# A change to a kernel

A Trainium2 kernel in raw Bass. Each change is traced through the code before it is run; then its result is given, and at the end why.

## The inputs

From the reference program:

~~~python
kernel_name = 'mk_decoder_postln_d2_seqx_r4_061b62'
~~~

The reference program's inputs, by name, type and shape:

~~~text
x: float32 [8, 256, 256]
ctx_1024: float32 [8, 256, 256]
L0_attn_norm1_w: float32 [256]
L0_attn_norm1_b: float32 [256]
L0_attn_wq: float32 [256, 256]
L0_attn_bq: float32 [256]
L0_attn_wk: float32 [256, 256]
L0_attn_bk: float32 [256]
L0_attn_wv: float32 [256, 256]
L0_attn_bv: float32 [256]
L0_attn_wg: float32 [256, 256]
L0_attn_bg: float32 [256]
L0_attn_wo: float32 [256, 256]
L0_attn_bo: float32 [256]
L0_attn_gn_w: float32 [256]
L0_attn_gn_b: float32 [256]
L0_attn_norm2_w: float32 [256]
L0_attn_norm2_b: float32 [256]
L0_attn_w_in: float32 [256, 1364]
L0_attn_b_in: float32 [1364]
L0_attn_w_out: float32 [682, 256]
L0_attn_b_out: float32 [256]
L0_xattn_w_q: float32 [256, 256]
L0_xattn_b_q: float32 [256]
L0_xattn_w_k: float32 [256, 256]
L0_xattn_b_k: float32 [256]
L0_xattn_w_v: float32 [256, 256]
L0_xattn_b_v: float32 [256]
L0_xattn_w_o: float32 [256, 256]
L0_xattn_b_o: float32 [256]
L0_ffn_W_r: float32 [256, 256]
L0_ffn_W_k: float32 [256, 256]
L0_ffn_W_v: float32 [256, 256]
L0_ffn_mu_r: float32 [256]
L0_ffn_mu_k: float32 [256]
L1_attn_W_qkv: float32 [256, 768]
L1_attn_b_qkv: float32 [768]
L1_attn_W_out: float32 [256, 256]
L1_attn_b_out: float32 [256]
L1_attn_rel_emb_k: float32 [129, 16]
L1_attn_rel_emb_v: float32 [129, 16]
L1_xattn_igate_w: float32 [4, 768]
L1_xattn_igate_b: float32 [4]
L1_xattn_fgate_w: float32 [4, 768]
L1_xattn_fgate_b: float32 [4]
L1_xattn_out_w: float32 [256]
L1_ffn_w_q: float32 [256, 2048]
L1_ffn_bn_gamma: float32 [2048]
L1_ffn_bn_beta: float32 [2048]
L1_ffn_keys: float32 [8, 64, 2, 128]
L1_ffn_down_embed: float32 [4096, 256]
L1_ffn_up_embed: float32 [4096, 256]
~~~

## The kernel

This version passes the check below. Parts that the changes do not touch are left out, as marked.

~~~python
from contextlib import ExitStack
import concourse.bass as bass
from concourse import mybir
import numpy as np
P = 128
BATCHES = 8
SEQ = 256
D = 256
DC = D // P
TT = SEQ // P
HEADS = 16
HD = D // HEADS
GROUPS = 4
HID = 682
HC = 6
# ... lines 16 to 23 left out
AX = mybir.AxisListType
# ... lines 25 to 27 left out
def over(ap, n):
    return ap.unsqueeze(ap.ndim).broadcast_to(list(ap.shape) + [n])
def batch_of(ap, n):
    return ap[bass.ds(n, 1)].rearrange("a (t p) d -> p (a t) d", p=P)
def load_all(engine, sem, pairs):
    for to, what in pairs:
        engine.dma_start(to, what).then_inc(sem, 16)
    return 16 * len(pairs)
def stream_batches(sp, x_in, x_out, xin, yout, x_loaded, x_used, y_ready, stored, nb, also=None):
# ... lines 37 to 55 left out
def tiles(b):
    return b[:].rearrange("p (t d) -> p t d", t=2)
def turn(pe, dst, src, ident):
    for t in range(TT):
        for c in range(DC):
            last = pe.transpose(dst[:, c, t * P:t * P + P], src[:, t, c * P:c * P + P], ident[:])
    return last
def project(pe, dst, wt, src):
    for c in range(DC):
        last = pe.matmul(dst, wt[:, c], src[:, c, :], start=c == 0, stop=c == DC - 1)
    return last
def by_token(pe, dst, src, wt):
    for t in range(TT):
        for c in range(DC):
            last = pe.matmul(dst[:, t, :], src[:, c, t * P:t * P + P], wt[:, c, :],
                             start=c == 0, stop=c == DC - 1)
    return last
ROWS = 32
def place(h):
    g, r = h // 4, h % 4
    return g // 2, g % 2, ROWS * r
def row_stats(dve, src, st, mv, ve):
    for t in range(TT):
        dve.bn_stats(st[:, t, :], src[:, t, :])
    dve.drain()
    for t in range(TT):
        dve.bn_aggr(mv[:, t, :], st[:, t, :])
    dve.drain()
    return dve.tensor_scalar(ve, mv[:, :, 1], LN_EPS, None, ALU.add)
def normalise(dve, out, src, mv, rs):
    return [dve.tensor_scalar(out[:, t, :], src[:, t, :], mv[:, t, 0:1], rs[:, t:t + 1],
                              ALU.subtract, ALU.mult) for t in range(TT)]
def retention_layer(nc, mem, bank, ident_in, x_in, x_out, w, nb):
    def sb(name, shape, dt=F32):
        return mem.enter_context(nc.sbuf_tensor("ret_" + name, [P] + shape, dt))
    def sem(name):
        return nc.alloc_semaphore("ret_" + name)
    def own_keys(b):
        return b.rearrange("p (t s) -> p t s", t=TT)[:, :, 0:P]
    ident = sb("ident", [P])
    wq, wk, wv, wg, wo = (sb(n, [DC, D]) for n in ("wq", "wk", "wv", "wg", "wo"))
# ... lines 97 to 99 left out
    own, bq_own = sb("own", [2]), sb("bq_own", [2, DC])
# ... lines 101 to 103 left out
    bv, bg, bo, gn_w, gn_b, b_out = (rows[:, k, :] for k in range(6))
    half = sb("half", [2])
    xin, xhat, xnT = sb("xin", [2, TT, D]), sb("xhat", [2, TT, D]), sb("xnT", [2, DC, SEQ])
    VW = 32
    qT, kT = sb("qT", [2, 2, DC, SEQ]), sb("kT", [2, DC, SEQ])
    v, gate = sb("v", [2, TT, HEADS, VW]), sb("gate", [2, TT, D])
    rU = sb("rU", [2, GROUPS, SEQ])
    NS = 8
    SCORE_BANKS = (1, 2, 5, 6)
    probs = sb("probs", [NS, 512])
# ... lines 114 to 116 left out
    x_bo, x1, x_x1 = sb("x_bo", [2, TT, D]), sb("x1", [2, TT, D]), sb("x_x1", [2, TT, D])
    x2T, y = xnT, gated
    hT, su, yout = sb("hT", [2, HC, SEQ]), sb("su", [2, SEQ]), sb("yout", [2, TT, D])
    st, mv = sb("st", [2, TT, 6]), sb("mv", [2, TT, 2])
    ve, rs = sb("ve", [2, 2]), sb("rs", [2, 2])
    loaded, x_used = sem("loaded"), sem("x_used")
    rU_ready, rU_turned, v_faded, far_ready = sem("rU_ready"), sem("rU_turned"), sem("v_faded"), sem("far_ready")
    x_loaded = [sem(f"x_loaded{u}") for u in range(2)]
    consts, var1, rstd1, xhat_ready = sem("consts"), sem("var1"), sem("rstd1"), sem("xhat_ready")
    turned, xnT_ready = sem("turned"), sem("xnT_ready")
    q_mm, q_ready, k_mm, k_ready = sem("q_mm"), sem("q_ready"), sem("k_mm"), sem("k_ready")
    v_mm, v_ready, g_mm, g_biased = sem("v_mm"), sem("v_ready"), sem("g_mm"), sem("g_biased")
    gate_ready, s_mm, probs_ready, ret_mm = sem("gate_ready"), sem("s_mm"), sem("probs_ready"), sem("ret_mm")
    cen_ready, sq_ready, gvar, groot = sem("cen_ready"), sem("sq_ready"), sem("gvar"), sem("groot")
    gn_ready, gated_ready, gT_mm, gT_ready = sem("gn_ready"), sem("gated_ready"), sem("gT_mm"), sem("gT_ready")
    xbo_ready, o_mm, x1_ready, xx_ready = sem("xbo_ready"), sem("o_mm"), sem("x1_ready"), sem("xx_ready")
# ... lines 133 to 135 left out
    var3, rstd3, y_ready = sem("var3"), sem("rstd3"), sem("y_ready")
    stored = [sem(f"stored{u}") for u in range(2)]
# ... lines 138 to 140 left out
    with nc.Block() as block:
# ... lines 142 to 147 left out
            def turn_of_sp(i, more):
                if more:
                    for u in range(2):
                        sp.wait_ge(x_used, 2 * i + u + 1)
                        sp.dma_start(xin[:, u], batch_of(x_in, 2 * i + u + 2)).then_inc(x_loaded[u], 16)
                for u in range(2):
                    sp.wait_ge(y_ready, 2 * i + u + 1)
                    sp.dma_start(batch_of(x_out, 2 * i + u), yout[:, u]).then_inc(stored[u], 16)
# ... lines 156 to 337 left out
        def _(pe):
            pe.wait_ge(loaded, 16 * len(loads))
            pe.wait_ge(consts, 1)
            with pe.Fori(0, nb // 2) as i:
# ... lines 342 to 344 left out
                for u in range(2):
# ... lines 346 to 348 left out
                    for wt, b, done in ((wq, 1, q_mm), (wk, 2, k_mm)):
                        for g in range(2):
                            last = project(pe, tiles(bank[4 * u + b])[:, g], wt[:, :, g * P:g * P + P], x)
                        last.then_inc(done, 1)
                    by_token(pe, tiles(bank[4 * u + 3]), x, wv).then_inc(v_mm, 1)
                    by_token(pe, tiles(bank[4 * u]), x, wg).then_inc(g_mm, 1)
                for u in range(2):
                    n = 2 * i + u
                    def scores(g):
                        if g == 0:
                            pe.wait_ge(g_biased, n + 1)
                            pe.wait_ge(q_ready, 2 * i + 2)
                            pe.wait_ge(k_ready, 2 * i + 2)
                        for t in range(TT):
                            for r in range(4):
                                c, par, at = place(4 * g + r)
                                if t == 0 and g >= 1:
                                    pe.wait_ge(far_ready, n * HEADS + 4 * g + r - 3)
                                last = pe.matmul(bank[SCORE_BANKS[r]][:, 256 * t:256 * t + 256 - P * t],
                                                 kT[at:at + ROWS, u, c, t * P:t * P + P],
                                                 qT[at:at + ROWS, u, par, c, t * P:SEQ], start=True, stop=True)
                                if t == TT - 1:
                                    last.then_inc(s_mm, 1)
                    def values(g):
                        if g == 0:
                            pe.wait_ge(v_faded, n + 1)
                        pe.wait_ge(far_ready, n * HEADS + 4 * g + 4)
                        for t in range(TT):
                            for k in range(4):
                                h, j = 4 * g + k, 32 * k
                                r = tiles(bank[4 * u + 3 * (g // 2)])[j:j + VW, g % 2, :]
                                last = pe.matmul(r[:, t * P:256], v[:, u, t, h, :],
                                                 probs[:, h % NS, 256 * t:256 * t + 256 - P * t],
                                                 start=t == 0, stop=t == TT - 1)
                        return last
                    scores(0)
                    for g in range(GROUPS):
                        if g + 1 < GROUPS:
                            scores(g + 1)
                        last = values(g)
                    last.then_inc(ret_mm, 1)
                for u in range(2):
                    pe.wait_ge(rU_ready, 2 * i + u + 1)
                    for t in range(TT):
                        for g in range(GROUPS):
                            last = pe.transpose(bank[4 * u + 1 + t][:, g * P:g * P + P],
                                                rU[:, u, g, t * P:t * P + P], ident[:])
                    last.then_inc(rU_turned, 1)
                for u in range(2):
                    pe.wait_ge(gated_ready, 2 * i + u + 1)
                    turn(pe, tiles(bank[4 * u + 1]), gated[:, u], ident).then_inc(gT_mm, 1)
                for u in range(2):
                    pe.wait_ge(gT_ready, 2 * i + u + 1)
                    by_token(pe, tiles(bank[4 * u + 2]), gT[:, u], wo).then_inc(o_mm, 1)
                for u in range(2):
                    pe.wait_ge(xhat2_ready, 2 * i + u + 1)
                    turn(pe, tiles(bank[4 * u]), xhat[:, u], ident).then_inc(turned2, 1)
                for u in range(2):
                    n = 2 * i + u
                    pe.wait_ge(x2T_ready, n + 1)
                    for c in range(HC):
# ... lines 410 to 412 left out
                        for half_w in range(2):
                            last = project(pe, b[:, half_w, :], w_in[:, :, half_w, c, :], x2T[:, u])
                        last.then_inc(uv_mm, 1)
                for u in range(2):
                    n = 2 * i + u
                    pe.wait_ge(h_ready, n * HC + HC)
                    for t in range(TT):
                        for c in range(HC):
                            last = pe.matmul(tiles(bank[4 * u])[:, t, :], hT[:, u, c, t * P:t * P + P], w_out[:, c, :],
                                      start=c == 0, stop=c == HC - 1)
                    last.then_inc(out_mm, 1)
def cross_attention_layer(nc, mem, bank, ident_in, x_in, x_out, w, nb):
    def sb(name, shape, dt=F32):
# ... lines 426 to 431 stand in the diff
    bq, bk = cols[:, 0:2], cols[:, 2:4]
# ... lines 433 to 498 stand in the diff
            pool.memset(v[:], 1.0)
            pool.wait_ge(loaded, 16 * len(loads))
            pool.tensor_scalar(other[:], own[:], -1.0, 1.0, ALU.mult, ALU.add)
            pool.tensor_scalar(scale_own[:], own[:], SCALE, None, ALU.mult)
            pool.tensor_tensor(bk_own[:], bk.unsqueeze(1).broadcast_to([P, 2, DC]), over(own[:], DC), ALU.mult)
            pool.drain()
# ... lines 505 to 675 stand in the diff
    def sem(name):
        return nc.alloc_semaphore("mix_" + name)
    ident = sb("ident", [P])
    wr, wk, wv = sb("wr", [DC, D]), sb("wk", [DC, D]), sb("wv", [DC, D])
    mu, mu_rest = sb("mu", [4]), sb("mu_rest", [4])
    half = sb("half", [2])
    xin, shifted = sb("xin", [2, TT, D]), sb("shifted", [2, DC, SEQ + 1])
    before, mixed = sb("before", [2, 2, DC, SEQ]), sb("mixed", [2, 2, DC, SEQ])
    r, relu_k, k_act = sb("r", [2, TT, D]), sb("relu_k", [2, DC, SEQ]), sb("k_act", [2, DC, SEQ])
    y, yout = sb("y", [2, TT, D]), sb("yout", [2, TT, D])
    st, mv, ve, rs = sb("st", [2, TT, 6]), sb("mv", [2, TT, 2]), sb("ve", [2, 2]), sb("rs", [2, 2])
    loaded, x_used, consts = sem("loaded"), sem("x_used"), sem("consts")
    x_loaded, stored = [sem(f"x_loaded{u}") for u in range(2)], [sem(f"stored{u}") for u in range(2)]
    turned, xT_ready, before_ready, mixed_ready = (sem("turned"), sem("xT_ready"), sem("before_ready"),
                                                   sem("mixed_ready"))
    r_mm, r_ready, k_mm, relu_ready, k_act_ready = (sem("r_mm"), sem("r_ready"), sem("k_mm"),
                                                    sem("relu_ready"), sem("k_act_ready"))
    v_mm, var, rstd, y_ready = sem("v_mm"), sem("var"), sem("rstd"), sem("y_ready")
    loads = [(ident[:], ident_in), (mu[:], w["mu"]), (wr[:], w["wr"]), (wk[:], w["wk"]), (wv[:], w["wv"])]
    with nc.Block() as block:
        @block.sync
        def _(sp):
            load_all(sp, loaded, loads)
            stream_batches(sp, x_in, x_out, xin, yout, x_loaded, x_used, y_ready, stored, nb)
        @block.gpsimd
        def _(pool):
            pool.memset(half[:], -0.5)
            pool.memset(shifted[:], 0.0)
            pool.drain()
            pool.wait_ge(loaded, 16 * len(loads))
            pool.tensor_scalar(mu_rest[:], mu[:], -1.0, 1.0, ALU.mult, ALU.add).then_inc(consts, 1)
            with pool.Fori(0, nb // 2) as i:
                for u in range(2):
                    pool.wait_ge(var, 2 * i + u + 1)
                    pool.tensor_tensor(rs[:, u], ve[:, u], half[:], ALU.pow).then_inc(rstd, 1)
        @block.scalar
        def _(act):
            act.wait_ge(loaded, 16 * len(loads))
            act.wait_ge(consts, 1)
            with act.Fori(0, nb // 2) as i:
                for u in range(2):
                    act.wait_ge(turned, 2 * i + u + 1)
                    nc.scalar.activation(shifted[:, u, :, 1:SEQ + 1], tiles(bank[4 * u]), ACT.Copy)\
                        .then_inc(xT_ready, 1)
                for u in range(2):
                    act.wait_ge(xT_ready, 2 * i + u + 1)
                    for k in range(2):
                        for c in range(DC):
                            last = nc.scalar.activation(before[:, u, k, c, :], shifted[:, u, c, 0:SEQ], ACT.Copy,
                                                        scale=mu_rest[:, 2 * k + c:2 * k + c + 1])
                    last.then_inc(before_ready, 1)
                for u in range(2):
                    act.wait_ge(k_mm, 2 * i + u + 1)
# ... lines 729 to 732 left out
        def _(dve):
            dve.wait_ge(loaded, 16 * len(loads))
            with dve.Fori(0, nb // 2) as i:
# ... lines 736 to 748 left out
                for u in range(2):
                    dve.wait_ge(r_ready, 2 * i + u + 1)
                    dve.wait_ge(v_mm, 2 * i + u + 1)
                    dve.tensor_tensor(y[:, u], tiles(bank[4 * u + 3]), r[:, u], ALU.mult)
                    dve.drain()
                    dve.tensor_tensor(y[:, u], y[:, u], xin[:, u], ALU.add).then_inc(x_used, 1)
                    dve.drain()
                    row_stats(dve, y[:, u], st[:, u], mv[:, u], ve[:, u]).then_inc(var, 1)
# ... lines 757 to 761 left out
        def _(pe):
# ... lines 763 to 776 left out
def relative_attention_layer(nc, mem, bank, ident_in, x_in, x_out, w, nb):
    def sb(name, shape, dt=F32):
        return mem.enter_context(nc.sbuf_tensor("rel_" + name, [P] + shape, dt))
    def sem(name):
        return nc.alloc_semaphore("rel_" + name)
    SCALE = HD ** -0.5
# ... lines 783 to 786 left out
    WIDE = 640
    VW = 32
    UNITS = GROUPS * nb
    PW = 2 * ROW
    ident = sb("ident", [P])
    wq, wk, wv, wo = (sb(n, [DC, D]) for n in ("wq", "wk", "wv", "wo"))
    cols, bo = sb("cols", [8]), sb("bo", [D])
    bq, bk, bv, far_v = cols[:, 0:2], cols[:, 2:4], cols[:, 4:6], cols[:, 6:8]
    own, minus_own, bq_own = sb("own", [2]), sb("minus_own", [2]), sb("bq_own", [2, DC])
# ... lines 796 to 798 left out
    XS = 6
    xin, xT = sb("xin", [XS, TT, D]), sb("xT", [2, DC, SEQ])
    qT, kT, v = sb("qT", [2, 2, DC, SEQ]), sb("kT", [2, DC, SEQ]), sb("v", [3, TT, HEADS, VW])
    qr = sb("qr", [2, 2, ROW, 2])
    bias = sb("bias", [2, TT, 2, SEQ, 2])
    summed, low = sb("summed", [4, TT, SEQ]), sb("low", [4, TT])
    probs, pT = sb("probs", [2, 2, WIDE, 2]), sb("pT", [3, 4, TT, SEQ])
    by_dist, wT = sb("by_dist", [3, TT, 2, NEAR + 1, 2]), sb("wT", [2, 2, 2, SEQ])
    oU, rsum = sb("oU", [2, GROUPS, SEQ]), sb("rsum", [TT, HEADS])
    o, oT, yout = sb("o", [2, TT, D]), sb("oT", [2, DC, SEQ]), sb("yout", [2, TT, D])
    half = sb("half", [2])
    st, mv, ve, rs = sb("st", [2, TT, 6]), sb("mv", [2, TT, 2]), sb("ve", [2, 2]), sb("rs", [2, 2])
    qr_rows = [nc.dram_tensor(f"rel_qr_rows{k}", (P, 2, PW), F32, kind="Internal").ap() for k in range(2)]
    p_rows = [nc.dram_tensor(f"rel_p_rows{k}", (P, 2, PW), F32, kind="Internal").ap() for k in range(2)]
    loaded, consts, const_mm, const_ready = sem("loaded"), sem("consts"), sem("const_mm"), sem("const_ready")
    x_loaded, stored = [sem(f"x_loaded{k}") for k in range(XS)], [sem(f"stored{k}") for k in range(2)]
    turned, xT_ready, q_mm, k_mm, v_mm = sem("turned"), sem("xT_ready"), sem("q_mm"), sem("k_mm"), sem("v_mm")
    q_ready, k_ready, v_ready, xbo_ready = sem("q_ready"), sem("k_ready"), sem("v_ready"), sem("xbo_ready")
    qr_mm, qr_act, qr_dve = sem("qr_mm"), sem("qr_act"), sem("qr_dve")
    qr_saved, bias_loaded = [sem(f"qr_saved{k}") for k in range(2)], [sem(f"bias_loaded{k}") for k in range(2)]
    s_mm, summed_ready, probs_ready = sem("s_mm"), sem("summed_ready"), sem("probs_ready")
    p_saved, dist_loaded = [sem(f"p_saved{k}") for k in range(2)], [sem(f"dist_loaded{k}") for k in range(3)]
    far_ready, pT_mm, pT_act, pT_dve = sem("far_ready"), sem("pT_mm"), sem("pT_act"), sem("pT_dve")
    wT_mm, wT_dve, wT_act, values_mm, oU_ready = (sem("wT_mm"), sem("wT_dve"), sem("wT_act"), sem("values_mm"),
                                                  sem("oU_ready"))
    oU_turned, o_ready, o_turned, oT_ready, o_mm = (sem("oU_turned"), sem("o_ready"), sem("o_turned"),
                                                    sem("oT_ready"), sem("o_mm"))
    x_used, var, rstd, y_ready = sem("x_used"), sem("var"), sem("rstd"), sem("y_ready")
# ... lines 827 to 836 left out
    STEPS = range(-6, UNITS + 6)
    def unit(k):
        return k if 0 <= k < UNITS else None
    def batch(k):
        return k // GROUPS if k % GROUPS == 0 and 0 <= k // GROUPS < nb else None
# ... lines 842 to 847 left out
    def values_of(s):
        return unit(s - 2)
    def x_turn_of(s):
        return batch(s + 6)
# ... lines 852 to 855 left out
    def o_turn_of(s):
        return batch(s - 7)
    def out_of(s):
        return batch(s - 8)
    def head(U, r):
        return (U // GROUPS,) + place(4 * (U % GROUPS) + r)
# ... lines 862 to 1172 left out
            def values(U):
                b, g = U // GROUPS, U % GROUPS
                pe.wait_ge(v_ready, b + 1)
                pe.wait_ge(pT_act, 2 * U + 2)
                pe.wait_ge(pT_dve, 2 * U + 2)
                if U >= 1:
                    pe.wait_ge(oU_ready, U)
                acc = tiles(bank[7])[:, U % 2]
                for c in range(TT):
                    for r in range(4):
                        pe.matmul(acc[VW * r:VW * r + VW], v[:, b % 3, c, 4 * g + r, :], pT[:, U % 3, r, c, :],
                                  start=c == 0, stop=False)
                pe.wait_ge(wT_dve, U + 1)
                pe.wait_ge(wT_act, U + 1)
                for t in range(TT):
                    for r in range(4):
                        last = pe.matmul(acc[VW * r:VW * r + VW, t * P:t * P + P], band_v[:, t],
                                         wT[:, U % 2, r // 2, r % 2, t * P:t * P + P], start=False, stop=t == TT - 1)
                last.then_inc(values_mm, 1)
# ... lines 1192 to 1242 left out
def mlstm_layer(nc, mem, bank, ident_in, x_in, x_out, w, nb):
    NH, DH = 4, 64
    def sb(name, shape, dt=F32, rows=P):
        return mem.enter_context(nc.sbuf_tensor("mls_" + name, [rows] + shape, dt))
    def sem(name):
        return nc.alloc_semaphore("mls_" + name)
    ident, mask, minus = sb("ident", [P]), sb("mask", [384]), sb("minus", [NH, P], rows=NH)
    w_gate, w_ctx = sb("w_gate", [3, DC, 2, NH]), sb("w_ctx", [DC, 2, NH])
    b_gate, out_w, scale = sb("b_gate", [2], rows=NH), sb("out_w", [D]), sb("scale", [D])
    half, ones = sb("half", [TT * NH]), sb("ones", [SEQ], rows=NH)
    xin, cin, cT, xT = sb("xin", [2, TT, D]), sb("cin", [2, TT, D]), sb("cT", [2, DC, SEQ]), sb("xT", [2, DC, SEQ])
# ... lines 1254 to 1263 left out
    y, yout = sb("y", [2, TT, D]), sb("yout", [2, TT, D])
    st, mv, ve, rs = sb("st", [2, TT, 6]), sb("mv", [2, TT, 2]), sb("ve", [2, 2]), sb("rs", [2, 2])
    loaded, consts = sem("loaded"), sem("consts")
    x_loaded, c_loaded = [sem(f"x_loaded{u}") for u in range(2)], [sem(f"c_loaded{u}") for u in range(2)]
    stored = [sem(f"stored{u}") for u in range(2)]
    turned, xT_ready, v_ready, ig_mm, fg_mm = (sem("turned"), sem("xT_ready"), sem("v_ready"), sem("ig_mm"),
                                               sem("fg_mm"))
# ... lines 1271 to 1276 left out
    hvar, hrstd, hn_ready, out_ready, var, rstd, y_ready = (sem("hvar"), sem("hrstd"), sem("hn_ready"),
                                                            sem("out_ready"), sem("var"), sem("rstd"), sem("y_ready"))
# ... lines 1279 to 1281 left out
    def context(n):
        return w["contextT"][bass.ds(n, 1)].rearrange("a (c p) s -> p (a c) s", p=P)
# ... lines 1284 to 1503 left out
def peer_layer(nc, mem, bank, ident_in, x_in, x_out, w, nb):
    PH, KD, NK, TOP = 8, 128, 64, 8
    BLOCKS = 2 * PH
# ... lines 1507 to 1510 left out
    def sb(name, shape, dt=F32, c=mem):
        return c.enter_context(nc.sbuf_tensor("per_" + name, [P] + shape, dt))
    def sem(name):
        return nc.alloc_semaphore("per_" + name)
    ident, ones, half = sb("ident", [P]), sb("ones", [P]), sb("half", [BLOCKS])
    down, up = sb("down", [DC, COLS, P]), sb("up", [COLS, D])
    w_sim, b_sim, neg_mean = sb("w_sim", [DC, BLOCKS * NK]), sb("b_sim", [BLOCKS * NK]), sb("neg_mean", [DC])
    loaded, consts, tables_loaded = sem("loaded"), sem("consts"), sem("tables_loaded")
    x_loaded = [sem(f"x_loaded{u}") for u in range(2)]
# ... lines 1520 to 1522 left out
        wq, wqT = sb("wq", [DC, BLOCKS, P], c=pre), sb("wqT", [BLOCKS, D], c=pre)
# ... lines 1524 to 1636 left out
    xin = sb("xin", [2, TT, D])
    xT, xcT = sb("xT", [2, DC, SEQ]), sb("xcT", [2, DC, SEQ])
# ... lines 1639 to 1653 left out
    yout = sb("yout", [2, TT, D])
    st, mv, ve, rs = sb("st", [2, TT, 6]), sb("mv", [2, TT, 2]), sb("ve", [2, 2]), sb("rs", [2, 2])
    x_read, x_used, iotas = [sem(f"x_read{u}") for u in range(2)], sem("x_used"), sem("iotas")
    stored = [sem(f"stored{u}") for u in range(2)]
# ... lines 1658 to 2033 left out
~~~

## The check

Each version is built for the chip and then run in the instruction-level simulator with its race detector on. The run must end, and the outputs must be finite and agree with the reference within bounds. A version can fail by a data race, a semaphore race, a deadlock, NaN or inf, wrong values, a read of memory that it has not written, or a refusal by the build. The simulator fills memory that was never written with NaN and refuses most reads of bytes that still belong to an earlier tile.

## Change 1, to the kernel above

~~~diff
--- before.py
+++ after.py
@@ -426,6 +426,11 @@
         return mem.enter_context(nc.sbuf_tensor("xat_" + name, [P] + shape, dt))
     def sem(name):
         return nc.alloc_semaphore("xat_" + name)
+    SCALE = HD ** -0.5
+    VW = 32
+    XS = 6
+    RING = 6
+    UNITS = GROUPS * nb
     ident = sb("ident", [P])
     wq, wk, wv, wo = (sb(n, [DC, D]) for n in ("wq", "wk", "wv", "wo"))
     cols, rows = sb("cols", [4]), sb("rows", [2, D])
@@ -433,66 +438,93 @@
     bv, bo = rows[:, 0, :], rows[:, 1, :]
     own, other, scale_own = sb("own", [2]), sb("other", [2]), sb("scale_own", [2])
     bq_own, bk_own = sb("bq_own", [2, DC]), sb("bk_own", [2, DC])
-    SCALE = HD ** -0.5
-    VW = 32
     half = sb("half", [2])
-    xin, cT, xT = sb("xin", [2, TT, D]), sb("cT", [2, DC, SEQ]), sb("xT", [2, DC, SEQ])
-    qT, kT = sb("qT", [2, 2, DC, SEQ]), sb("kT", [2, 2, DC, SEQ])
-    v = sb("v", [2, TT, HEADS, VW])
+    xin, cT, xT = sb("xin", [XS, TT, D]), sb("cT", [2, DC, SEQ]), sb("xT", [2, DC, SEQ])
+    qT, kT = sb("qT", [3, 2, DC, SEQ]), sb("kT", [3, 2, DC, SEQ])
+    v = sb("v", [3, TT, HEADS, VW])
     mx, nmxT = sb("mx", [2, TT, HEADS]), sb("nmxT", [2, SEQ])
-    NS = 8
-    SCORE_BANKS = (1, 2, 5, 6)
-    probs = sb("probs", [NS, TT, SEQ])
-    oU, rsum = sb("oU", [2, GROUPS, SEQ]), sb("rsum", [2, TT, HEADS])
+    probs = sb("probs", [2, 4, TT, SEQ])
+    oU, rsum = sb("oU", [2, GROUPS, SEQ]), sb("rsum", [TT, HEADS])
     o, oT = sb("o", [2, TT, D]), sb("oT", [2, DC, SEQ])
-    x_bo, y, yout = sb("x_bo", [2, TT, D]), sb("y", [2, TT, D]), sb("yout", [2, TT, D])
+    yout = sb("yout", [2, TT, D])
     st, mv, ve, rs = sb("st", [2, TT, 6]), sb("mv", [2, TT, 2]), sb("ve", [2, 2]), sb("rs", [2, 2])
-    loaded, x_used, consts = sem("loaded"), sem("x_used"), sem("consts")
-    x_loaded, c_loaded = [sem(f"x_loaded{u}") for u in range(2)], [sem(f"c_loaded{u}") for u in range(2)]
+    loaded, consts = sem("loaded"), sem("consts")
+    x_loaded, c_loaded = [sem(f"x_loaded{k}") for k in range(XS)], [sem(f"c_loaded{u}") for u in range(2)]
     stored = [sem(f"stored{u}") for u in range(2)]
     nmx_placed = [sem(f"nmx_placed{u}") for u in range(2)]
     turned, xT_ready, q_mm, k_mm, v_mm = sem("turned"), sem("xT_ready"), sem("q_mm"), sem("k_mm"), sem("v_mm")
     q_ready, k_ready, v_ready = sem("q_ready"), sem("k_ready"), sem("v_ready")
     sq_mm, max_taken, mx_turned, nmxT_ready = sem("sq_mm"), sem("max_taken"), sem("mx_turned"), sem("nmxT_ready")
-    sk_mm, probs_ready, values_done, oU_ready, oU_turned = (sem("sk_mm"), sem("probs_ready"), sem("values_done"),
-                                                            sem("oU_ready"), sem("oU_turned"))
+    sk_mm, probs_ready, values_mm, oU_ready, oU_turned = (sem("sk_mm"), sem("probs_ready"), sem("values_mm"),
+                                                          sem("oU_ready"), sem("oU_turned"))
     o_ready, o_turned, oT_ready = sem("o_ready"), sem("o_turned"), sem("oT_ready")
-    xbo_ready, o_mm, var, rstd, y_ready = sem("xbo_ready"), sem("o_mm"), sem("var"), sem("rstd"), sem("y_ready")
+    xbo_ready, o_mm, x_used, var, rstd, y_ready = (sem("xbo_ready"), sem("o_mm"), sem("x_used"), sem("var"),
+                                                   sem("rstd"), sem("y_ready"))
     loads = [(ident[:], ident_in), (cols[:], w["cols"]), (rows[:], w["rows"].partition_broadcast(P)),
              (wq[:], w["wq"]), (wk[:], w["wk"]), (wv[:], w["wv"]), (wo[:], w["wo"]), (own[:], w["own"])]
     def context(n):
         return w["contextT"][bass.ds(n, 1)].rearrange("a (c p) s -> p (a c) s", p=P)
+    STEPS = range(-4, UNITS + 12)
+    def unit(k):
+        return k if 0 <= k < UNITS else None
+    def batch(k):
+        return k // GROUPS if k % GROUPS == 0 and 0 <= k // GROUPS < nb else None
+    def first_of(s):
+        return unit(s)
+    def second_of(s):
+        return unit(s - 5)
+    def values_of(s):
+        return unit(s - 6)
+    def x_turn_of(s):
+        return batch(s + 4)
+    def kv_of(s):
+        return batch(s + 3)
+    def q_of(s):
+        return batch(s + 1)
+    def mx_turn_of(s):
+        return batch(s - 4)
+    def oU_turn_of(s):
+        return batch(s - 10)
+    def o_turn_of(s):
+        return batch(s - 11)
+    def out_of(s):
+        return batch(s - 12)
+    def head(U, r):
+        return (U // GROUPS,) + place(4 * (U % GROUPS) + r)
+    def first_bank(U, r):
+        return bank[(8 * U + r) % RING]
+    def second_bank(U, r):
+        return bank[(8 * (U + 5) + 4 + r) % RING]
+    sums, work = bank[6], bank[7]
     with nc.Block() as block:
         @block.sync
         def _(sp):
+            sp.dma_start(xin[:, 0], batch_of(x_in, 0)).then_inc(x_loaded[0], 16)
+            sp.dma_start(cT[:, 0], context(0)).then_inc(c_loaded[0], 16)
             load_all(sp, loaded, loads)
-            for u in range(2):
-                sp.sem_inc(stored[u], 16)
-                sp.dma_start(xin[:, u], batch_of(x_in, u)).then_inc(x_loaded[u], 16)
-                sp.dma_start(cT[:, u], context(u)).then_inc(c_loaded[u], 16)
-            def turn_of_sp(i, more):
-                if more:
-                    for u in range(2):
-                        sp.wait_ge(v_mm, 2 * i + u + 1)
-                        sp.dma_start(cT[:, u], context(2 * i + u + 2)).then_inc(c_loaded[u], 16)
-                for u in range(2):
-                    sp.wait_ge(nmxT_ready, 2 * i + u + 1)
+            sp.dma_start(cT[:, 1], context(1)).then_inc(c_loaded[1], 16)
+            for b in range(1, XS):
+                sp.dma_start(xin[:, b], batch_of(x_in, b)).then_inc(x_loaded[b], 16)
+            for s in STEPS:
+                if (b := kv_of(s - 1)) is not None and b + 2 < nb:
+                    sp.wait_ge(v_mm, b + 1)
+                    sp.dma_start(cT[:, b % 2], context(b + 2)).then_inc(c_loaded[b % 2], 16)
+                if (b := out_of(s - 1)) is not None and b + XS < nb:
+                    sp.wait_ge(x_used, b + 1)
+                    sp.dma_start(xin[:, b % XS], batch_of(x_in, b + XS)).then_inc(x_loaded[b % XS], 16)
+                if (b := mx_turn_of(s)) is not None:
+                    sp.wait_ge(nmxT_ready, b + 1)
                     for g in range(GROUPS):
                         c, par, _ = place(4 * g)
-                        sp.dma_start(qT[HD * (1 - par)::ROWS, u, par, c, :],
-                                     nmxT[4 * g:4 * g + 4, u, :]).then_inc(nmx_placed[u], 16)
-                if more:
-                    for u in range(2):
-                        sp.wait_ge(x_used, 2 * i + u + 1)
-                        sp.dma_start(xin[:, u], batch_of(x_in, 2 * i + u + 2)).then_inc(x_loaded[u], 16)
-                for u in range(2):
-                    sp.wait_ge(y_ready, 2 * i + u + 1)
-                    sp.dma_start(batch_of(x_out, 2 * i + u), yout[:, u]).then_inc(stored[u], 16)
-            with sp.Fori(0, nb // 2 - 1) as i:
-                turn_of_sp(i, True)
-            turn_of_sp(nb // 2 - 1, False)
-            for u in range(2):
-                sp.wait_ge(stored[u], 16 * (nb // 2) + 16)
+                        sp.dma_start(qT[HD * (1 - par)::ROWS, b % 3, par, c, :],
+                                     nmxT[4 * g:4 * g + 4, b % 2, :]).then_inc(nmx_placed[b % 2], 16)
+                if (b := out_of(s - 1)) is not None:
+                    sp.wait_ge(y_ready, b + 1)
+                    sp.dma_start(batch_of(x_out, b), yout[:, b % 2]).then_inc(stored[b % 2], 16)
+            sp.wait_ge(y_ready, nb)
+            sp.dma_start(batch_of(x_out, nb - 1), yout[:, (nb - 1) % 2]).then_inc(stored[(nb - 1) % 2], 16)
+            for k in range(2):
+                sp.wait_ge(stored[k], 16 * (nb // 2))
         @block.gpsimd
         def _(pool):
             pool.memset(half[:], -0.5)
@@ -505,171 +537,240 @@
             pool.tensor_tensor(bk_own[:], bk_own[:], over(other[:], DC), ALU.add)
             pool.tensor_tensor(bq_own[:], bq.unsqueeze(1).broadcast_to([P, 2, DC]), over(scale_own[:], DC),
                                ALU.mult).then_inc(consts, 1)
-            pool.drain()
-            with pool.Fori(0, nb // 2) as i:
-                for u in range(2):
-                    pool.wait_ge(x_loaded[u], 16 * (i + 1))
-                    pool.tensor_tensor(x_bo[:, u], xin[:, u], bo.unsqueeze(1).broadcast_to([P, TT, D]),
+            for s in STEPS:
+                if (b := x_turn_of(s)) is not None:
+                    pool.wait_ge(turned, b + 1)
+                    pool.tensor_tensor(xin[:, b % XS], xin[:, b % XS], bo.unsqueeze(1).broadcast_to([P, TT, D]),
                                        ALU.add).then_inc(xbo_ready, 1)
-                for u in range(2):
-                    pool.wait_ge(var, 2 * i + u + 1)
-                    pool.tensor_tensor(rs[:, u], ve[:, u], half[:], ALU.pow).then_inc(rstd, 1)
+                if (b := out_of(s)) is not None:
+                    pool.wait_ge(var, b + 1)
+                    pool.tensor_tensor(rs[:, b % 2], ve[:, b % 2], half[:], ALU.pow).then_inc(rstd, 1)
         @block.scalar
         def _(act):
             act.wait_ge(loaded, 16 * len(loads))
             act.wait_ge(consts, 1)
-            with act.Fori(0, nb // 2) as i:
-                for u in range(2):
-                    act.wait_ge(turned, 2 * i + u + 1)
-                    nc.scalar.activation(xT[:, u], tiles(bank[4 * u]), ACT.Copy).then_inc(xT_ready, 1)
-                for u in range(2):
-                    for done, b, to, bias, scale, ready in ((k_mm, 2, kT, bk_own, own, k_ready),
-                                                            (q_mm, 1, qT, bq_own, scale_own, q_ready)):
-                        act.wait_ge(done, 2 * i + u + 1)
-                        for par in range(2):
-                            for c in range(DC):
-                                last = nc.scalar.activation(to[:, u, par, c, :], tiles(bank[4 * u + b])[:, c, :],
-                                                            ACT.Identity, bias=bias[:, par, c:c + 1],
-                                                            scale=scale[:, par:par + 1])
-                        last.then_inc(ready, 1)
-                for u in range(2):
-                    act.wait_ge(mx_turned, 2 * i + u + 1)
-                    nc.scalar.activation(nmxT[0:HEADS, u, :], bank[4 * u][0:HEADS, 0:SEQ], ACT.Copy, scale=-1.0)\
+            def keep_projected(to, b, bias, scale):
+                for par in range(2):
+                    for c in range(DC):
+                        last = nc.scalar.activation(to[:, b % 3, par, c, :], tiles(work)[:, c, :], ACT.Identity,
+                                                    bias=bias[:, par, c:c + 1], scale=scale[:, par:par + 1])
+                return last
+            for s in STEPS:
+                if (b := mx_turn_of(s)) is not None:
+                    act.wait_ge(mx_turned, b + 1)
+                    if b >= 2:
+                        act.wait_ge(nmx_placed[b % 2], GROUPS * 16 * (b // 2))
+                    nc.scalar.activation(nmxT[0:HEADS, b % 2, :], work[0:HEADS, 0:SEQ], ACT.Copy, scale=-1.0)\
                         .then_inc(nmxT_ready, 1)
-                for u in range(2):
-                    for h in range(HEADS):
-                        m = (2 * i + u) * HEADS + h + 1
-                        act.wait_ge(sk_mm, m)
-                        nc.scalar.activation(probs[:, h % NS], tiles(bank[SCORE_BANKS[h % 4]]), ACT.Exp)\
+                if (b := x_turn_of(s)) is not None:
+                    act.wait_ge(turned, b + 1)
+                    if b >= 2:
+                        act.wait_ge(q_mm, b - 1)
+                    nc.scalar.activation(xT[:, b % 2], tiles(work), ACT.Copy).then_inc(xT_ready, 1)
+                if (b := kv_of(s)) is not None:
+                    act.wait_ge(k_mm, b + 1)
+                    if b >= 3:
+                        act.wait_ge(sk_mm, HEADS * (b - 2))
+                    keep_projected(kT, b, bk_own, own).then_inc(k_ready, 1)
+                if (b := q_of(s)) is not None:
+                    act.wait_ge(q_mm, b + 1)
+                    if b >= 3:
+                        act.wait_ge(sk_mm, HEADS * (b - 2))
+                    keep_projected(qT, b, bq_own, scale_own).then_inc(q_ready, 1)
+                if (U := values_of(s)) is not None:
+                    b = U // GROUPS
+                    act.wait_ge(values_mm, U + 1)
+                    if b >= 2 and U % GROUPS == 0:
+                        act.wait_ge(oU_turned, TT * (b - 1))
+                    nc.scalar.activation(oU[:, b % 2, U % GROUPS], tiles(sums)[:, U % 2], ACT.Copy)\
+                        .then_inc(oU_ready, 1)
+                if (U := second_of(s)) is not None:
+                    for r in range(4):
+                        act.wait_ge(sk_mm, 4 * U + r + 1)
+                        if r == 0 and U >= 2:
+                            act.wait_ge(values_mm, U - 1)
+                        nc.scalar.activation(probs[:, U % 2, r], tiles(second_bank(U, r)), ACT.Exp)\
                             .then_inc(probs_ready, 1)
-                for u in range(2):
-                    act.wait_ge(o_turned, 2 * i + u + 1)
-                    nc.scalar.activation(oT[:, u], tiles(bank[4 * u + 1]), ACT.Copy).then_inc(oT_ready, 1)
+                if (b := o_turn_of(s)) is not None:
+                    act.wait_ge(o_turned, b + 1)
+                    if b >= 2:
+                        act.wait_ge(o_mm, b - 1)
+                    nc.scalar.activation(oT[:, b % 2], tiles(work), ACT.Copy).then_inc(oT_ready, 1)
         @block.vector
         def _(dve):
             dve.wait_ge(loaded, 16 * len(loads))
             dve.wait_ge(consts, 1)
-            with dve.Fori(0, nb // 2) as i:
-                for u in range(2):
-                    dve.wait_ge(v_mm, 2 * i + u + 1)
+            def part_of_o(b, t):
+                dve.wait_ge(oU_turned, TT * b + t + 1)
+                parts = work[:].rearrange("p (h e) -> p h e", e=VW)
+                dve.reciprocal(rsum[:, t], parts[:, :, HD])
+                dve.drain()
+                dve.tensor_tensor(o[:, b % 2, t].rearrange("p (h e) -> p h e", e=HD), parts[:, :, 0:HD],
+                                  over(rsum[:, t], HD), ALU.mult).then_inc(o_ready, 1)
+            for s in STEPS:
+                if (U := first_of(s)) is not None:
+                    b = U // GROUPS
+                    for r in range(4):
+                        dve.wait_ge(sq_mm, 4 * U + r + 1)
+                        if b >= 2 and U % GROUPS == 0 and r == 0:
+                            dve.wait_ge(mx_turned, b - 1)
+                        dve.tensor_reduce(mx[:, b % 2, :, 4 * (U % GROUPS) + r], tiles(first_bank(U, r)), AX.X,
+                                          ALU.max).then_inc(max_taken, 1)
+                if (b := kv_of(s)) is not None:
+                    dve.wait_ge(v_mm, b + 1)
+                    if b >= 3:
+                        dve.wait_ge(values_mm, GROUPS * (b - 2))
                     for t in range(TT):
-                        last = dve.tensor_tensor(v[:, u, t, :, 0:HD],
-                                                 tiles(bank[4 * u + 3])[:, t, :].rearrange("p (h e) -> p h e", e=HD),
+                        last = dve.tensor_tensor(v[:, b % 3, t, :, 0:HD],
+                                                 tiles(work)[:, t, :].rearrange("p (h e) -> p h e", e=HD),
                                                  bv.rearrange("p (h e) -> p h e", e=HD), ALU.add)
                     last.then_inc(v_ready, 1)
-                for u in range(2):
-                    for h in range(HEADS):
-                        dve.wait_ge(sq_mm, (2 * i + u) * HEADS + h + 1)
-                        dve.tensor_reduce(mx[:, u, :, h], tiles(bank[4 * u + h % 4]), AX.X, ALU.max)\
-                           .then_inc(max_taken, 1)
-                for u in range(2):
-                    dve.wait_ge(values_done, 2 * i + u + 1)
-                    for k in range(2):
-                        last = dve.tensor_copy(oU[:, u, 2 * k:2 * k + 2, :], tiles(bank[4 * u + 3 * k]))
-                    last.then_inc(oU_ready, 1)
-                for u in range(2):
-                    dve.wait_ge(oU_turned, 2 * i + u + 1)
+                if (b := oU_turn_of(s)) is not None:
+                    if b >= 2:
+                        dve.wait_ge(o_turned, b - 1)
                     for t in range(TT):
-                        s = bank[4 * u + 1 + t][:].rearrange("p (h e) -> p h e", e=VW)
-                        dve.reciprocal(rsum[:, u, t], s[:, :, HD])
-                        dve.drain()
-                        last = dve.tensor_tensor(o[:, u, t].rearrange("p (h e) -> p h e", e=HD), s[:, :, 0:HD],
-                                                 over(rsum[:, u, t], HD), ALU.mult)
-                    last.then_inc(o_ready, 1)
-                for u in range(2):
-                    dve.wait_ge(o_mm, 2 * i + u + 1)
-                    dve.wait_ge(xbo_ready, 2 * i + u + 1)
-                    dve.tensor_tensor(y[:, u], tiles(bank[4 * u + 2]), x_bo[:, u], ALU.add).then_inc(x_used, 1)
+                        part_of_o(b, t)
+                if (b := out_of(s - 1)) is not None:
+                    dve.wait_ge(rstd, b + 1)
+                    normalise(dve, yout[:, b % 2], yout[:, b % 2], mv[:, b % 2], rs[:, b % 2])[-1].then_inc(y_ready, 1)
+                if (b := out_of(s)) is not None:
+                    dve.wait_ge(o_mm, b + 1)
+                    dve.wait_ge(xbo_ready, b + 1)
+                    if b >= 2:
+                        dve.wait_ge(stored[b % 2], 16 * (b // 2))
+                    dve.tensor_tensor(yout[:, b % 2], tiles(work), xin[:, b % XS], ALU.add).then_inc(x_used, 1)
                     dve.drain()
-                    row_stats(dve, y[:, u], st[:, u], mv[:, u], ve[:, u]).then_inc(var, 1)
-                for u in range(2):
-                    dve.wait_ge(rstd, 2 * i + u + 1)
-                    dve.wait_ge(stored[u], 16 * (i + 1))
-                    normalise(dve, yout[:, u], y[:, u], mv[:, u], rs[:, u])[-1].then_inc(y_ready, 1)
+                    row_stats(dve, yout[:, b % 2], st[:, b % 2], mv[:, b % 2], ve[:, b % 2]).then_inc(var, 1)
+            dve.wait_ge(rstd, nb)
+            b = nb - 1
+            normalise(dve, yout[:, b % 2], yout[:, b % 2], mv[:, b % 2], rs[:, b % 2])[-1].then_inc(y_ready, 1)
         @block.tensor
         def _(pe):
             pe.wait_ge(loaded, 16 * len(loads))
             pe.wait_ge(consts, 1)
-            with pe.Fori(0, nb // 2) as i:
-                for u in range(2):
-                    n = 2 * i + u
-                    pe.wait_ge(x_loaded[u], 16 * (i + 1))
-                    turn(pe, tiles(bank[4 * u]), xin[:, u], ident).then_inc(turned, 1)
-                    pe.wait_ge(c_loaded[u], 16 * (i + 1))
-                    for g in range(2):
-                        last = project(pe, tiles(bank[4 * u + 2])[:, g], wk[:, :, g * P:g * P + P], cT[:, u])
-                    last.then_inc(k_mm, 1)
-                    by_token(pe, tiles(bank[4 * u + 3]), cT[:, u], wv).then_inc(v_mm, 1)
-                    pe.wait_ge(xT_ready, n + 1)
-                    for g in range(2):
-                        last = project(pe, tiles(bank[4 * u + 1])[:, g], wq[:, :, g * P:g * P + P], xT[:, u])
-                    last.then_inc(q_mm, 1)
-                for u in range(2):
-                    n = 2 * i + u
-                    pe.wait_ge(q_ready, n + 1)
-                    pe.wait_ge(k_ready, n + 1)
-                    pe.wait_ge(v_ready, n + 1)
-                    for g in range(GROUPS):
-                        for t in range(TT):
-                            for r in range(4):
-                                c, par, at = place(4 * g + r)
-                                if t == 0 and g >= 1:
-                                    pe.wait_ge(max_taken, n * HEADS + 4 * g + r - 3)
-                                last = pe.matmul(bank[4 * u + r][:, 256 * t:256 * t + 256],
-                                                 qT[at:at + ROWS, u, par, c, t * P:t * P + P],
-                                                 kT[at:at + ROWS, u, par, c, :], start=True, stop=True)
-                                if t == TT - 1:
-                                    last.then_inc(sq_mm, 1)
-                for u in range(2):
-                    n = 2 * i + u
-                    pe.wait_ge(max_taken, (n + 1) * HEADS)
-                    for t in range(TT):
-                        last = pe.matmul(bank[4 * u][0:HEADS, t * P:t * P + P], mx[:, u, t, :], ident[:],
-                                         start=True, stop=True)
-                    last.then_inc(mx_turned, 1)
-                for u in range(2):
-                    n = 2 * i + u
-                    def scores(g):
-                        if g == 0:
-                            pe.wait_ge(nmx_placed[u], GROUPS * 16 * (i + 1))
-                        for t in range(TT):
-                            for r in range(4):
-                                c, par, at = place(4 * g + r)
-                                if t == 0 and g >= 1:
-                                    pe.wait_ge(probs_ready, n * HEADS + 4 * g + r - 3)
-                                last = pe.matmul(bank[SCORE_BANKS[r]][:, 256 * t:256 * t + 256],
-                                                 kT[at:at + ROWS, u, par, c, t * P:t * P + P],
-                                                 qT[at:at + ROWS, u, par, c, :], start=True, stop=True)
-                                if t == TT - 1:
-                                    last.then_inc(sk_mm, 1)
-                    def values(g):
-                        pe.wait_ge(probs_ready, n * HEADS + 4 * g + 4)
-                        for c in range(TT):
-                            for k in range(4):
-                                h, j = 4 * g + k, 32 * k
-                                last = pe.matmul(bank[4 * u + 3 * (g // 2)][j:j + VW, g % 2 * 256:g % 2 * 256 + 256],
-                                                 v[:, u, c, h, :], probs[:, h % NS, c, :],
-                                                 start=c == 0, stop=c == TT - 1)
-                        return last
-                    scores(0)
-                    for g in range(GROUPS):
-                        if g + 1 < GROUPS:
-                            scores(g + 1)
-                        last = values(g)
-                    last.then_inc(values_done, 1)
-                for u in range(2):
-                    pe.wait_ge(oU_ready, 2 * i + u + 1)
-                    for t in range(TT):
-                        for g in range(GROUPS):
-                            last = pe.transpose(bank[4 * u + 1 + t][:, g * P:g * P + P],
-                                                oU[:, u, g, t * P:t * P + P], ident[:])
-                    last.then_inc(oU_turned, 1)
-                for u in range(2):
-                    pe.wait_ge(o_ready, 2 * i + u + 1)
-                    turn(pe, tiles(bank[4 * u + 1]), o[:, u], ident).then_inc(o_turned, 1)
-                for u in range(2):
-                    pe.wait_ge(oT_ready, 2 * i + u + 1)
-                    by_token(pe, tiles(bank[4 * u + 2]), oT[:, u], wo).then_inc(o_mm, 1)
+            def first(U):
+                b = U // GROUPS
+                pe.wait_ge(q_ready, b + 1)
+                pe.wait_ge(k_ready, b + 1)
+                for t in range(TT):
+                    for r in range(4):
+                        _, c, par, at = head(U, r)
+                        if t == 0 and r < 2 and U >= 1:
+                            pe.wait_ge(max_taken, 4 * (U - 1) + r + 3)
+                        if t == 0 and r >= 2 and U >= 6:
+                            pe.wait_ge(probs_ready, 4 * (U - 6) + r - 1)
+                        last = pe.matmul(first_bank(U, r)[:, 256 * t:256 * t + 256],
+                                         qT[at:at + ROWS, b % 3, par, c, t * P:t * P + P],
+                                         kT[at:at + ROWS, b % 3, par, c, :], start=True, stop=True)
+                        if t == TT - 1:
+                            last.then_inc(sq_mm, 1)
+            def second(U):
+                b = U // GROUPS
+                pe.wait_ge(nmx_placed[b % 2], GROUPS * 16 * (b // 2 + 1))
+                for t in range(TT):
+                    for r in range(4):
+                        _, c, par, at = head(U, r)
+                        if t == 0 and r < 2 and U >= 1:
+                            pe.wait_ge(probs_ready, 4 * (U - 1) + r + 3)
+                        if t == 0 and r >= 2:
+                            pe.wait_ge(max_taken, min(4 * (U + 5) + r - 1, 4 * UNITS))
+                        last = pe.matmul(second_bank(U, r)[:, 256 * t:256 * t + 256],
+                                         kT[at:at + ROWS, b % 3, par, c, t * P:t * P + P],
+                                         qT[at:at + ROWS, b % 3, par, c, :], start=True, stop=True)
+                        if t == TT - 1:
+                            last.then_inc(sk_mm, 1)
+            def values(U):
+                b, g = U // GROUPS, U % GROUPS
+                pe.wait_ge(v_ready, b + 1)
+                pe.wait_ge(probs_ready, 4 * U + 4)
+                if U >= 1:
+                    pe.wait_ge(oU_ready, U)
+                for c in range(TT):
+                    for r in range(4):
+                        last = pe.matmul(tiles(sums)[VW * r:VW * r + VW, U % 2], v[:, b % 3, c, 4 * g + r, :],
+                                         probs[:, U % 2, r, c, :], start=c == 0, stop=c == TT - 1)
+                last.then_inc(values_mm, 1)
+            def turn_maxima(b, m):
+                pe.wait_ge(max_taken, HEADS * (b + 1))
+                if m < nb:
+                    pe.wait_ge(q_ready, m + 1)
+                if m >= 3:
+                    pe.wait_ge(oT_ready, m - 2)
+                for t in range(TT):
+                    last = pe.matmul(work[0:HEADS, t * P:t * P + P], mx[:, b % 2, t, :], ident[:],
+                                     start=True, stop=True)
+                last.then_inc(mx_turned, 1)
+            def turn_x(b, m):
+                pe.wait_ge(x_loaded[b % XS], 16 * (b // XS + 1))
+                if m >= 0:
+                    pe.wait_ge(q_ready, m + 1)
+                if m >= 1:
+                    pe.wait_ge(nmxT_ready, m)
+                turn(pe, tiles(work), xin[:, b % XS], ident).then_inc(turned, 1)
+            def project_k(b, m):
+                pe.wait_ge(c_loaded[b % 2], 16 * (b // 2 + 1))
+                pe.wait_ge(xT_ready, b + 1)
+                if m >= 3:
+                    pe.wait_ge(x_used, m - 2)
+                for g in range(DC):
+                    last = project(pe, tiles(work)[:, g], wk[:, :, g * P:g * P + P], cT[:, b % 2])
+                last.then_inc(k_mm, 1)
+            def project_v(b):
+                pe.wait_ge(k_ready, b + 1)
+                by_token(pe, tiles(work), cT[:, b % 2], wv).then_inc(v_mm, 1)
+            def project_q(b, m):
+                pe.wait_ge(v_ready, b + 1)
+                if m >= 2:
+                    pe.wait_ge(o_ready, TT * (m - 1))
+                for g in range(DC):
+                    last = project(pe, tiles(work)[:, g], wq[:, :, g * P:g * P + P], xT[:, b % 2])
+                last.then_inc(q_mm, 1)
+            def turn_oU(b, t, m):
+                if t == 0:
+                    pe.wait_ge(oU_ready, GROUPS * (b + 1))
+                    pe.wait_ge(v_ready, min(m + 2, nb))
+                    if m >= 3:
+                        pe.wait_ge(x_used, m - 2)
+                else:
+                    pe.wait_ge(o_ready, TT * b + 1)
+                for g in range(GROUPS):
+                    last = pe.transpose(work[:, g * P:g * P + P], oU[:, b % 2, g, t * P:t * P + P], ident[:])
+                last.then_inc(oU_turned, 1)
+            def turn_o(b, m):
+                pe.wait_ge(o_ready, TT * (b + 1))
+                pe.wait_ge(q_ready, min(m + 2, nb))
+                turn(pe, tiles(work), o[:, b % 2], ident).then_inc(o_turned, 1)
+            def project_out(b, m):
+                pe.wait_ge(oT_ready, b + 1)
+                pe.wait_ge(xT_ready, min(m + 2, nb))
+                pe.wait_ge(nmxT_ready, min(m, nb))
+                by_token(pe, tiles(work), oT[:, b % 2], wo).then_inc(o_mm, 1)
+            for s in STEPS:
+                m = s // GROUPS
+                if (U := first_of(s)) is not None:
+                    first(U)
+                if (b := mx_turn_of(s)) is not None:
+                    turn_maxima(b, m)
+                if (b := kv_of(s)) is not None:
+                    project_k(b, m)
+                if (b := oU_turn_of(s)) is not None:
+                    turn_oU(b, 0, m)
+                if (b := q_of(s)) is not None:
+                    project_q(b, m)
+                if (U := values_of(s)) is not None:
+                    values(U)
+                if (b := x_turn_of(s)) is not None:
+                    turn_x(b, m)
+                if (U := second_of(s)) is not None:
+                    second(U)
+                if (b := kv_of(s)) is not None:
+                    project_v(b)
+                if (b := oU_turn_of(s)) is not None:
+                    turn_oU(b, 1, m)
+                if (b := o_turn_of(s)) is not None:
+                    turn_o(b, m)
+                if (b := out_of(s)) is not None:
+                    project_out(b, m)
 def channel_mix_layer(nc, mem, bank, ident_in, x_in, x_out, w, nb):
     def sb(name, shape, dt=F32):
         return mem.enter_context(nc.sbuf_tensor("mix_" + name, [P] + shape, dt))
~~~

### Trace

1. Hunks of the diff, in order.
   - Constants: `SCALE` and `VW` move up; `XS`, `RING`, `UNITS` are new.
   - Buffers: `xin` gets 6 slots, `qT`, `kT`, `v` 3, `probs` becomes `[2,4,TT,SEQ]`, `rsum` loses a dimension; `x_bo` and `y` go.
   - Semaphores: `x_loaded` becomes six; `values_done` becomes `values_mm`.
   - Schedule: `STEPS = range(-4, UNITS + 12)` and the `*_of(s)` functions; score banks rotate over 0-5, `sums` is bank 6, `work` is bank 7.
   - SP: unrolled loads, `nmxT` to `qT` DMAs, stores inside the loop, one more store after it.
   - Pool: bias added in place into `xin`; `rs` power.
   - ACT: `xT`, `kT`, `qT`, `nmxT`, `oU`, `probs`, `oT` copies by step.
   - DVE: maxima, `v`, `o`, `yout` sum and statistics, normalisation one step later, one more normalisation after the loop.
   - PE: `first`, `second`, `values` and the users of `work`, by step.

2. Space. The large buffers per partition in bytes are: weights 8192, rows 2048, `xin` 12288, `cT`+`xT` 8192, `qT`, `kT`, `v` 36864, `nmxT` 2048, `probs` 16384, `oU` 8192, `o`+`oT` 8192, `yout` 4096. These total roughly 106 KB, well below the limit of about 208 KiB.

3. Score banks. First heads of step s use slot 8s+r, second heads 8s+4+r, modulo 6.
   - First, r<2: slot 8s+r-6 is first(s-1) head r+2, and `4 * (U - 1) + r + 3` covers it.
   - First, r≥2: the previous slot is second of step s-1, U-6, head r-2, and `4 * (U - 6) + r - 1` covers it.
   - Second, r<2: the previous is second(U-1) head r+2, covered by `4 * (U - 1) + r + 3`. At U=0 (s=5), bank 2 was last used by first(4) head 0. It needs `max_taken` 17, and first(5) already waited for 19.
   - Second, r≥2: the previous is first(U+5) head r-2, covered by the `min(...)` wait, which the cap turns into 128 at the end. There, older second heads are covered by the r<2 waits of the same call. The rotation closes.

4. `work` (bank 7), with m = s//4. At s=4m the order is maxima of m-1, x of m+1, output of m-3. At 4m+1 it is k then v of m+1. At 4m+2 it is the two `oU` turns of m-2. At 4m+3 it is q of m+1, then o of m-2.
   - `project_k` waits for `xT_ready` m+2 and, for m≥3, `x_used` m-2, the reader of output m-3.
   - `project_v` waits for `k_ready`; `turn_oU` 0 for `v_ready` m+2 and `x_used`; `turn_oU` 1 for `o_ready` 2b+1.
   - `project_q` waits for `o_ready` 2(m-1) = 2(b'+1) with b'=m-2; `turn_o` for `q_ready` m+2.
   - `turn_maxima` waits for `q_ready` m+1 and `oT_ready` m-2. `turn_x` waits for `nmxT_ready` m, and `project_out` for both of those copies.
   - At m=9 and 10 the caps give 8, and `oT_ready` b+1 covers the preceding o turn. Every reader is awaited.

5. Could the engines wait in a ring? Step s=13 (m=3): PE runs first(13), `project_k(4)` on `x_used` 1, values(7), second(8), `project_v(4)` on `k_ready` 5. DVE reached the sum of batch 0 at s=12 after its maxima of s=12. ACT does k of batch 4 before its `values` and `second`, matching PE. At s=10, DVE needs `oU_turned` 2. PE's turn 1 comes after values(4) and second(5), whose `max_taken` was raised by DVE earlier in s=10. No ring appears.

6. Three-slot reuse. `kT` and `qT` slot b%3 is rewritten after `sk_mm` 16(b-2), all score products of batch b-3. `v` waits for `values_mm` 4(b-2). `probs[:, U % 2]` waits for `values_mm` U-1, which is values(U-2) done. `nmxT` waits for its four DMAs, 64·(b//2). `xin` is modified by Pool only after `turned`, and it is reloaded after `x_used`. These close.

7. Steady-state output path. DVE writes `yout[:, b % 2]` after `stored[b % 2]` reaches 16(b//2). For b=2 that is 16, the store of batch 0. Normalisation follows at the next step on `rstd`. This is sound in the middle of the run.

8. How often is the last batch normalised and stored? `out_of(s)` is `batch(s - 12)`. With `BATCHES` = 8 taken for `nb`, `UNITS` = 32 and `STEPS` runs -4 to 43. Batch 7 needs s-12 = 28, so s=40. The delayed branch `out_of(s - 1)` therefore fires for batch 7 at s=41, inside the range. In general this is step UNITS+9, below UNITS+12, so the count does not depend on `nb`.
   DVE at s=41 waits for `rstd` 8, normalises `yout[:, 1]` in place and raises `y_ready` to 8. Steps 42 and 43 contain nothing for DVE. After the loop, `dve.wait_ge(rstd, nb)` is already met, and `b = nb - 1` normalises `yout[:, 1]` in place again, raising `y_ready` to 9.

9. SP at s=41 waits for `y_ready` 8 and starts the store of `yout[:, 1]` to batch 7. After the loop `sp.wait_ge(y_ready, nb)` is met at 8 and the same store is issued again.
   Does any line hold the second DVE normalisation until the first store has read `yout`? The only `stored` wait on DVE is in the `out_of(s)` branch, last run at s=40 with 16·3 = 48. None follows. The DMA read of `yout[:, 1]` and DVE's second write start on the same event with nothing between them.

10. More on the same tail. The two stores write the same DRAM rows of batch 7, and no wait separates them; the Trainium skill's DMA page says that neither queue nor engine orders two DMAs, only the completion semaphore. The second normalisation also reads what the first wrote with no `dve.drain()` between them, and the skill's Vector page says program order alone does not make that safe.

11. `stored[1]` receives five increments of 16, 80 in all, while SP waits for 64. That wait can be met by a mixture of both stores, so it is a semaphore fault too, but it follows the accesses above. The values would also be wrong: a second subtraction of `mv` and multiplication by `rs` changes batch 7.

12. Weighing. Bank rotation, `work` and slot reuse hold. The duplicated tail is reached on every schedule, and it is an unordered DVE write against a DMA read of `yout[:, 1]`. The mixed `stored` wait and wrong values come behind it. The forecast is a data race at the end of the cross-attention layer.

Verdict before the run: it fails with a data race (chance of passing: 4 in 100).

### Result

The version failed with a data race.

~~~text
RaceCondition: Single-core race (core 0)
READ(xat_yout) without proper synchronization with prior op WRITE(xat_yout) which is DVE instruction #767, but this READ is only synchronized with DVE instructions through #766.
Prior Instruction I-2379 : DVE TensorScalarPtr wait:S[xat_rstd]>=8 out=[dt.float32@xat_yout_set+512:[[1024, 128], [1, 256]]] in=[dt.float32@xat_yout_set+512:[[1024, 128], [1, 256]], dt.float32@xat_mv_set+4:[[8, 128], [1, 1]], dt.float32@xat_rs_set+2:[[4, 128], [1, 1]]] op0=AluOpType.subtract reverse0=False op1=AluOpType.mult reverse1=False apply_transpose=False is_tensor_scalar_addr=False is_scalar_tensor_tensor=False is_tensor_tensor_scan=False negate_second_output=False 
Current Instruction I-2382 : DVE TensorScalarPtr wait:S[xat_rstd]>=8 out=[dt.float32@xat_yout_set+512:[[1024, 128], [1, 256]]] in=[dt.float32@xat_yout_set+512:[[1024, 128], [1, 256]], dt.float32@xat_mv_set+4:[[8, 128], [1, 1]], dt.float32@xat_rs_set+2:[[4, 128], [1, 1]]] op0=AluOpType.subtract reverse0=False op1=AluOpType.mult reverse1=False apply_transpose=False is_tensor_scalar_addr=False is_scalar_tensor_tensor=False is_tensor_tensor_scan=False negate_second_output=False 
~~~

## Trying a fix

Steps 8 and 10 found it: with `nb` 8, I-2379 and I-2382 are batch 7's normalisation in the loop and again after it, both at `xat_rstd` 8. A repair must keep one normalisation and store; ending `STEPS` after step 40 removes both loop copies and keeps both tails.

~~~diff
--- before.py
+++ after.py
@@ -465,5 +465,5 @@
     def context(n):
         return w["contextT"][bass.ds(n, 1)].rearrange("a (c p) s -> p (a c) s", p=P)
-    STEPS = range(-4, UNITS + 12)
+    STEPS = range(-4, UNITS + 9)
     def unit(k):
         return k if 0 <= k < UNITS else None
~~~

The last step becomes 40, where `project_out` and the sum of batch 7 run. `out_of(s - 1)` no longer reaches batch 7, so each tail runs once, `y_ready` ends at 8 and `stored[1]` at 64. Every other last stage falls before step 40, so no awaited count is lost. The remaining risk is a second fault in the rotation of `work` or the score banks, hidden because the run stopped here; the printed waits appear to close both. Chance of passing: 91 in 100.

The patched version passed the check.

The pass confirms that the shorter range removes the reported race and that the outputs agree; it does not try the chip, where the patched version was not run. The patch cures the fault and adds no order. It gives up nothing of the change: steps 41 to 43 held only batch 7's loop copies of the normalisation and store. Deleting the DVE and SP tails and keeping the range would be another place to mend, by the code.

## Why change 1 failed

The Trainium skill's Vector page gives the rule: program order does not make a read after a write on the same engine safe. Before the change, each batch was normalised once, from `y` into `yout`, so nothing normalised `yout` again.

A chip is exposed too, though perhaps not through the reported pair. The t=1 normalisation lies between the two, and the Vector page has it measured that one intervening op removes the staleness. By the code, however, the second normalisation changes `yout[:, 1]` while SP's stores, released at `y_ready` 8, may be reading it. Normally that gives wrong or mixed rows for batch 7. The failing version was not run on a chip.

The trace in hindsight. The forecast of a data race was right. Step 8 decided it by finding batch 7 normalised at s=41 and again after the loop. The reported pair is the one in step 10, "no `dve.drain()` between them".

Step 12 picks another pair than the reported one in making the race "an unordered DVE write against a DMA read": the message names a DVE read after a DVE write. The pair of step 12 is unordered too, by the code. Step 9 is false in saying that the DMA read and the second write "start on the same event": the store waits for `y_ready` 8, while the DVE write waits for `rstd` 8, met earlier.

The message settles only the DVE pair. The unordered DMA read against the second DVE write, the duplicate store, the five `stored[1]` increments against a wait for 64, and the wrong values follow from the code but no message shows them; the patched version has none of them.

To carry over. When a loop is unrolled with a stage delayed by one step and a tail is added after it, compute the last step at which the delayed branch fires and check that the tail does not repeat it on the same buffer.
